# A change to a kernel

A Trainium2 kernel in raw Bass. Each change is traced through the code before it is run; then its result is given, and at the end why.

## The inputs

From the reference program:

~~~python
kernel_name = 'mk_sandwich_d1_jaxref_r8_2a0493'
~~~

The reference program's inputs, by name, type and shape:

~~~text
L0_attn_x: float32 [4, 512, 256]
L0_attn_Wq: float32 [2048, 256]
L0_attn_Wkv: float32 [256, 256]
L0_attn_Wkvh: float32 [32, 256]
L0_attn_Wg: float32 [32, 256]
L0_attn_Wout: float32 [256, 2048]
L0_ffn_router: float32 [256, 8]
L0_ffn_w_up_gate: float32 [8, 256, 352]
L0_ffn_w_down: float32 [8, 176, 256]
L0_ffn_shared_w_up_gate: float32 [256, 1408]
L0_ffn_shared_w_down: float32 [704, 256]
~~~

## The kernel

This version passes the check below. Parts that the changes do not touch are left out, as marked.

~~~python
from contextlib import ExitStack
import numpy as np
import concourse.bass as bass
from concourse import mybir
F32 = mybir.dt.float32
F32R = mybir.dt.float32r
BF16 = mybir.dt.bfloat16
U32 = mybir.dt.uint32
ALU = mybir.AluOpType
ACT = mybir.ActivationFunctionType
AX = mybir.AxisListType
P = 128
# ... lines 13 to 17 left out
S_BANKS = [[3], [2, 0], [1]]
# ... lines 19 to 23 left out
def decoder_layer(nc, x, wq, w0, wout, cos_t, sin_t, ident, causal, before, iota8,
                  router, w_up, w_dn, sw_up, sw_dn, out, dims):
    B, SEQ, H, D, E, NE, NS, CAP, HID, SHID = dims
# ... lines 27 to 30 left out
    UNITS = H * B
# ... lines 32 to 57 left out
    inv_dram = nc.dram_tensor("inverse_sums", [UNITS, SEQ], F32).ap()
# ... lines 59 to 62 left out
    with ExitStack() as ctx:
# ... lines 64 to 71 left out
        KB = 1024
        SLAB = 207 * KB
        ctx.enter_context(nc.sbuf_tensor("slab", [P, SLAB // 4], F32))
        def place(name, at, shape, dt=F32):
# ... lines 76 to 134 left out
        def tables_at(g, at):
            out = []
            for name, shape, dt in (("logit", [TPB, NE], F32), ("top", [TPB, NE], F32), ("top_at", [TPB, NE], U32),
                                    ("top_f", [TPB, NE], F32), ("oh", [2, TPB, NE], F32), ("pos_sb", [TPB, NE], F32),
                                    ("pos_oh", [2, TPB, NE], F32), ("slot", [2, TPB], F32), ("slot_in", [2, TPB], F32)):
# ... lines 140 to 142 left out
        VALUES = R2 + 32 * KB
        KEYS = R1 + 32 * KB
        tables, used = zip(tables_at(0, VALUES + 2 * KB), tables_at(1, KEYS + 4 * KB),
# ... lines 146 to 153 left out
        def split_view(n, at=0):
# ... lines 155 to 158 left out
        at = R2
# ... lines 160 to 169 left out
        at = R2 + 32 * KB
# ... lines 171 to 213 left out
        dve_c = sem("dve_c")
# ... lines 215 to 230 left out
        s_psum, max_ready, exp_ready, inv_ready = sem("s_psum"), sem("max_ready"), sem("exp_ready"), sem("inv_ready")
# ... lines 232 to 241 left out
        s_psum_g, s_silu, s_hid_ready, sy_psum, sy_taken = (
            sem("s_psum_g"), sem("s_silu"), sem("s_hid_ready"), sem("sy_psum"), sem("sy_taken"))
        logit_psum, logit_copied, token_psum = (
            sem("logit_psum"), sem("logit_copied"), sem("token_psum"))
        gap_ready, egap_ready, rows_known = sem("gap_ready"), sem("egap_ready"), sem("rows_known")
        chosen_ready, pos_psum, pos_taken, slots_ready = (
            sem("chosen_ready"), sem("pos_psum"), sem("pos_taken"), sem("slots_ready"))
        scattered = [sem("scattered0"), sem("scattered1"), sem("scattered_after")]
        token_taken = sem("token_taken")
        xg_in, up_in, dn_in = ([sem(f"{n}{r}") for r in range(2)] for n in ("xg_in", "up_in", "dn_in"))
        up_hi_ready, up_ready = sem("up_hi_ready"), sem("up_ready")
        xg_psum, xg_hi_ready, xg_ready = sem("xg_psum"), sem("xg_hi_ready"), sem("xg_ready")
        gu_psum, silu_ready, gu_free = sem("gu_psum"), sem("silu_ready"), sem("gu_free")
        pad_ready, hid_hi_ready, hid_ready = sem("pad_ready"), sem("hid_hi_ready"), sem("hid_ready")
        dn_hi_ready, dn_ready = sem("dn_hi_ready"), sem("dn_ready")
        yo_psum, yo_ready, yo_stored = sem("yo_psum"), sem("yo_ready"), sem("yo_stored")
        got_in = [sem(f"got_in{r}") for r in range(GR)]
        got_used = sem("got_used")
        out_ready = {"pool": sem("out_ready_pool"), "dve": sem("out_ready_dve")}
        stored = sem("stored")
        LAST_LN = [(b * TPB, (b + 1) * TPB) for b in range(B - 1)] + [(t, t + 2) for t in (TILES - 4, TILES - 2)]
        def tok(b):
            return slice(b * SEQ, (b + 1) * SEQ)
        def head(i):
            return i % H
        def batch(i):
            return i // H
        def back_step(b):
            return H * (b + 1) + 1
        WQ_FIRST = 2 * WCH
        WO_FIRST = 2
        def wq_part(h):
            return h // WCH if h < WQ_FIRST else h - WQ_FIRST + 2
        def wq_head(i):
            return i + WQ_FIRST if i + WQ_FIRST < H else None
        def wo_head(i):
            return i + WO_FIRST if i + WO_FIRST < H else None
        def y_tile(b, t):
            at = b * SEQ + t % 2 * E
            return y_back[:, t // 2, at:at + E]
        XG_BANKS = [(0, 0), (1, 1), (2, None)]
        XG_W = 4 * P
        def xg_src(bank):
            return ps[2][:, 0:EO * P].rearrange("p (o n) -> p o n", o=EO) if bank == 2 else ps[bank][:]
        def xg_dst(buf, o):
            return buf[:, :, XG_W:CAP] if o is None else buf[:, o, 0:XG_W]
        YO_BANKS = [(0, 2), (2, 2), (4, 1)]
        TURN_BANKS = [(4, 5), (6, 3), (7, 4), (6, 7)]
        GATE_BANK, KEY_BANK, VALUE_BANK = [2, 4, 5, 6], [1, 5, 6, 7], [7, 6, 7, 6]
        FACTOR_STEP = 7
        def turn_bank(b, o):
            return (1 if b < B - 1 else 0) + o
# ... lines 294 to 301 stand in the diff
            return [(b, i - route_step(b)) for b in range(ROUTED)]
        def quarter(n):
            return n % 2, n // 2 * 2
        def quarters(b, n):
            return B * EO + 4 * b + n
# ... lines 307 to 313 stand in the diff
        POS_AT = 384
        def logit_parts(g):
            return 2 * (g + 1) if g < ROUTED else ROUTED + g + 1
        def group_tiles(g):
            return slice(g * TPB, (g + 1) * TPB)
        def xn2_tile(t):
            b = t // TPB
            return xn2_first[b][:, t % TPB, :] if b < ROUTED else xn2_after[:, t, :]
        def sw_cols(part, i):
            g, w = 2 * P * i, SHW[part][i]
            return ((g, g + w), (g + w, g + 2 * w)) if SHG[part][i] == 2 else ((g, g + 2 * w),)
        def sh_products(j, i, n):
            part = j // B
            return part * B * sum(SHG[0]) + j % B * sum(SHG[part]) + sum(SHG[part][:i]) + n
        def three_pass(pe, psum, w_hi, w_lo, m_hi, m_lo):
            for o in range(EO):
                for j, (w, m) in enumerate(((w_hi, m_hi), (w_hi, m_lo), (w_lo, m_hi))):
                    last = pe.matmul(psum, w(o), m(o), start=(o == 0 and j == 0),
                                     stop=(o == EO - 1 and j == 2))
            return last
        block = ctx.enter_context(nc.Block())
        @block.sync
        def _(sp):
            sp.dma_start(x_sb[:, 0:2, :], x_v[0, :, 0:2, :]).then_inc(x_in[0], 16)
            sp.dma_start(w0_raw[:], w0).then_inc(w0_in, 16)
            sp.dma_start(id_f[:], ident).then_inc(id_in, 16)
            for b in range(1, B):
                sp.dma_start(x_sb[:, b * TPB:(b + 1) * TPB, :], x_v[b]).then_inc(x_in[b], 16)
            sp.dma_start(causal_f[:], causal).then_inc(consts_in, 16)
            sp.dma_start(iota_sb[:], iota8).then_inc(consts_in, 16)
            sp.dma_start(rt_raw[:], router).then_inc(consts_in, 16)
            sp.dma_start(before_f[:], before).then_inc(consts_in, 16)
            for c in range(1, WC):
                sp.dma_start(wq_raw[:, c * WCH:(c + 1) * WCH, :].rearrange("p h (o d) -> p h o d", o=EO),
                             wq[c * WCH:(c + 1) * WCH].rearrange("h p o d -> p h o d")).then_inc(wq_in[c], 16)
                if c == 1:
                    for d in range(WC):
                        sp.dma_start(wo_raw[:, d * WCH:(d + 1) * WCH, :],
                                     wout[d * WCH:(d + 1) * WCH].rearrange("h d e -> d h e")).then_inc(wo_in[d], 16)
            sp.wait_ge(hc_ready, 1)
            sp.dma_start(kvh_dram[0:2 * H, :], hc_t[0:2 * H, :]).then_inc(kvh_stored, 16)
            sp.wait_ge(kvh_stored, 16)
            def load_kh_row(i):
                if i >= 2:
                    sp.wait_ge(kh_ready, i - 1)
                row = batch(i) * 2 * H + head(i)
                sp.dma_start(kh_row[:, i % 2, :], kvh_dram[row:row + 1, :].to_broadcast([P, SEQ])) \
                    .then_inc(kh_row_in[i % 2], 16)
            def spread_inverse(i):
                sp.wait_ge(inv_ready, i + 1)
                sp.dma_start(inv_dram[i].rearrange("(t g c) -> g t c", t=NT, c=SQ),
                             inv_t[0:P:SQ, i % 2, :, :]).then_inc(inv_stored[i % 2], 16)
# ... lines 366 to 385 left out
            for i in range(UNITS):
# ... lines 387 to 392 left out
                if i + 5 < UNITS:
# ... lines 394 to 400 left out
                if i + 2 < UNITS:
                    spread_inverse(i + 2)
            sp.wait_ge(proj_psum, UNITS)
# ... lines 404 to 419 left out
            for b in range(ROUTED):
                sp.wait_ge(scattered[b], 2 * TPB * 16)
            sp.wait_ge(scattered[ROUTED], 2 * (TILES - ROUTED * TPB) * 16)
# ... lines 423 to 449 left out
        def _(act):
# ... lines 451 to 488 left out
            def values_of(b):
                act.wait_ge(v_psum, b + 1)
                act.copy(vp[:, b * TPB:(b + 1) * TPB, :], ps[VALUE_BANK[b]][:]).then_inc(v_ready, 1)
            def head_of_wq(h0, h1):
                act.wait_ge(wq_in[h0 // WCH], 16)
                act.copy(wq_hi[:, h0:h1, :, :].rearrange("p h o d -> p (h o d)"),
                         wq_raw[:, h0:h1, :].rearrange("p h n -> p (h n)")).then_inc(wq_hi_ready, 1)
            def head_of_wo(h):
                act.wait_ge(wo_in[h // WCH], 16)
                act.copy(wo_hi[:, h, :], wo_raw[:, h, :]).then_inc(wo_hi_ready, 1)
            def swap_q(i):
                act.wait_ge(q_psum, i + 1)
                if i:
                    act.wait_ge(q_ready, i)
                act.copy(q_sw[0:64, :], ps_qo[64:128, :])
                act.copy(q_sw[64:128, :], ps_qo[0:64, :]).then_inc(q_swapped, 1)
            def exps(i, groups=range(3)):
                for k in groups:
                    tiles = S_BANKS[k]
                    act.wait_ge(max_ready, 3 * i + (k + 1))
                    if i >= 2:
                        act.wait_ge(pt_psum, 3 * (i - 1))
                    for nt in tiles:
                        bank, at = s_slot(nt)
                        w = P * (nt + 1)
                        ins = act.activation(prob[:, i % 2, ROW_AT[nt]:ROW_AT[nt] + w], ps_s[bank][:, at:at + w], ACT.Exp,
                                             scale=-1.0, bias=neg_max[:, i % 2, nt:nt + 1], accum_out=row_sum[:, i % 2, nt:nt + 1])
                    ins.then_inc(exp_ready, 1)
            def first_turned(i):
                act.wait_ge(pt_psum, 3 * i + 1)
                if i >= 2:
                    act.wait_ge(o_psum, i - 1)
                col = batch(i) * H + head(i)
                act.activation(pt[:, i % 2, COL_AT[0]:COL_AT[0] + SEQ], ps_pt[0][:], ACT.Copy,
                               scale=vcol[:, 0, col:col + 1]).then_inc(pt_first_ready, 1)
            def head_of_keys(i):
                act.wait_ge(kh_scaled, i + 1 - PLAIN)
                if i >= 2:
                    act.wait_ge(s_psum, 3 * (i - 1))
                act.copy(k_hi[:, i % 2, :], kh_row[:, i % 2, :]).then_inc(kh_hi_ready, 1)
            def head_of_queries(i):
                act.wait_ge(q_sum_ready, i + 1 - PLAIN)
                if i >= 2:
                    act.wait_ge(s_psum, 3 * (i - 1))
                act.copy(q_hi[:, i % 2, :], q_sw[:]).then_inc(q_hi_ready, 1)
            def head_of_output(i):
                act.wait_ge(o_ready, i + 1)
                if i >= 2:
                    act.wait_ge(proj_psum, i - 1)
                act.copy(o_hi[:, i % 2, :], o_t[:]).then_inc(o_hi_ready, 1)
            def x_normed(b, tiles=range(TPB)):
                act.wait_ge(shift_ready, b + 1)
# ... lines 541 to 547 stand in the diff
                for t in tiles:
                    g = b * TPB + t
                    act.activation(xn2_tile(g), x_sb[:, g, :], ACT.Identity, scale=rstd[:, g:g + 1],
                                   bias=shift[:, g:g + 1]).then_inc(xn2_ready, 1)
            def head_of_quarter(b, n):
                o, t = quarter(n)
                act.wait_ge(xt_psum, quarters(b, n + 1))
                at = b * SEQ + t * P
                act.copy(xt_hi[:, o, at:at + 2 * P], ps_s[SPARE][:, SPARE_AT:SPARE_AT + 2 * P]).then_inc(xt_hi_ready, 1)
            def half_of_logits(b, half):
                act.wait_ge(logit_psum, 2 * b + half + 1)
                act.wait_ge(o_psum, H * (b + 2))
                act.copy(logit_rows[b][0:32, half * 2 * P:(half + 1) * 2 * P], ps_s[SPARE][0:32, SPARE_AT:SPARE_AT + 2 * P]) \
                    .then_inc(logit_copied, 1)
            def turned_head(b):
                for o in range(EO):
                    act.wait_ge(xt_psum, halves(b, o + 1))
                    act.copy(xt_hi[:, o, tok(b)], ps[turn_bank(b, o)][:]).then_inc(xt_hi_ready, 1)
            def silus(j, tiles=range(SH)):
                for i in tiles:
                    w = SHW[j // B][i]
                    act.wait_ge(s_psum_g, sh_products(j, i, 1))
                    act.activation(s_sg[0:w, i, :], ps[2 * i][0:w, :], ACT.Silu).then_inc(s_silu, 1)
            def logits_copied(g):
                act.wait_ge(logit_psum, logit_parts(g))
                act.copy(logit_rows[g][0:32, :], ps[LOGIT_BANK[g]][0:32, :]).then_inc(logit_copied, 1)
            def factors_as_columns(k):
                act.wait_ge(vcol_psum, k + 1)
                if k:
                    src = ps[5][:].rearrange("p (m b c) -> p m b c", m=TPB, b=B)[:, :, 1:, H:]
                    act.copy(vcol[:, :, H:].rearrange("p m (b h) -> p m b h", b=B - 1), src).then_inc(vcol_ready, 1)
                else:
                    src = ps[6][:, 0:TPB * 2 * H].rearrange("p (m c) -> p m c", m=TPB)[:, :, H:]
                    act.copy(vcol[:, :, 0:H], src).then_inc(vcol_ready, 1)
            std_of_first()
            act.activation(neg_max[:, 0, 0:1], eps_sb[:, 0:1], ACT.Sigmoid)
            act.wait_ge(w0_in, 16)
            act.copy(w0_hi[:], w0_raw[:]).then_inc(w0_hi_ready, 1)
            head_of_wq(0, WCH)
            head_of(0)
            gates_of(0)
            act.activation(neg_max[:, 0, 1:2], eps_sb[:, 0:1], ACT.Exp)
            normalize_x(1)
            swapped_keys(0)
            head_of(1)
            values_of(0)
            swap_q(0)
            gates_of(1)
            normalize_x(2)
            swapped_keys(1)
            values_of(1)
            swap_q(1)
# ... lines 600 to 614 left out
            for i in range(UNITS):
                if i + 3 < UNITS:
# ... lines 617 to 626 left out
                if i + 3 < UNITS:
# ... lines 628 to 630 left out
                if i == UNITS - 1:
                    turned_head(ROUTED)
# ... lines 633 to 635 left out
                if i + 2 < UNITS:
                    exps(i + 2, [0])
                if i + 3 < UNITS:
# ... lines 639 to 641 left out
                if i + 2 < UNITS:
                    exps(i + 2, [1, 2])
                if i == UNITS - 2:
                    x_normed(ROUTED)
                head_of_output(i)
                for b, n in routes(i):
                    if 0 <= n < 4:
                        head_of_quarter(b, n)
                    elif 4 <= n < 6:
# ... lines 651 to 656 left out
            logits_copied(ROUTED)
# ... lines 658 to 711 left out
        def _(pe):
# ... lines 713 to 740 left out
            def values(b):
                if b == 3:
                    pe.wait_ge(gate_copied, 4)
                for t in range(TPB):
                    ts = slice(b * SEQ + t * P, b * SEQ + (t + 1) * P)
                    ins = three_pass(pe, ps[VALUE_BANK[b]][:, t * P:(t + 1) * P], lambda o: xt_hi[:, o, ts],
                                     lambda o: xt_lo[:, o, ts], lambda o: w0_hi[:, o, P:2 * P], lambda o: w0_lo[:, o, P:2 * P])
# ... lines 748 to 767 left out
            def scores(i, groups=range(3)):
# ... lines 769 to 771 left out
                for k in groups:
                    tiles = S_BANKS[k]
                    if i:
                        pe.wait_ge(exp_ready, 3 * (i - 1) + (k + 1))
                    for nt in tiles:
# ... lines 777 to 780 left out
                        for j, (q_, k_) in enumerate(passes):
                            ins = pe.matmul(ps_s[bank][:, at:at + w], q_[:, r, qs], k_[:, r, 0:w],
                                            start=(nt == tiles[0] and j == 0),
                                            stop=(nt == tiles[-1] and j == len(passes) - 1))
# ... lines 785 to 803 left out
            def weigh_values(i):
                n = min(i + 4, UNITS)
                pe.wait_ge(q_swapped, n)
                pe.wait_ge(q_cos_ready, n)
                if i:
                    pe.wait_ge(o_ready, i)
                b = batch(i)
                for k, tiles in enumerate(PT_BANKS):
                    pe.wait_ge(pt_rest_ready, 2 * i + k) if k else pe.wait_ge(pt_first_ready, i + 1)
                    for mt in tiles:
                        cols = slice(COL_AT[mt], COL_AT[mt] + SEQ - mt * P)
                        ins = pe.matmul(ps_qo[:, mt * P:SEQ], vp[:, b * TPB + mt, :], pt[:, i % 2, cols],
                                        start=(mt == 0), stop=(mt == PT_BANKS[-1][-1]))
                ins.then_inc(o_psum, 1)
            def gather_output(i):
                h, b, r = head(i), batch(i), i % 2
                if h == 0 and b:
                    pe.wait_ge(y_taken, 2 * b)
                if b == 0:
                    pe.wait_ge(wo_ready, h + 1)
                pe.wait_ge(o_hi_ready, i + 1)
                for j, (w, o_) in enumerate(((wo_hi, o_hi), (wo_lo, o_hi), (wo_hi, o_lo))):
                    if j == 2:
                        pe.wait_ge(o_lo_ready, i + 1)
                    for t in range(TPB):
                        at = t % 2 * E
                        ins = pe.matmul(ps_acc[t // 2][:, at:at + E], o_[:, r, t * P:(t + 1) * P], w[:, h, :],
                                        start=(h == 0 and j == 0 and t % 2 == 0), stop=(h == H - 1 and j == 2 and t % 2 == 1))
                ins.then_inc(proj_psum, 1)
            def turn(b):
                pe.wait_ge(xn2_ready, (b + 1) * TPB)
                if b == ROUTED:
                    pe.wait_ge(exp_ready, 3 * UNITS)
                for o in range(EO):
                    for t in range(TPB):
                        ins = pe.transpose(ps[turn_bank(b, o)][:, t * P:(t + 1) * P],
                                           xn2_after[:, b * TPB + t, o * P:(o + 1) * P], id_f[:])
                    ins.then_inc(xt_psum, 1)
            def turn_quarter(b, n):
                o, t0 = quarter(n)
                pe.wait_ge(xn2_ready, b * TPB + t0 + 2)
                for t in range(t0, t0 + 2):
                    at = SPARE_AT + (t - t0) * P
                    ins = pe.transpose(ps_s[SPARE][:, at:at + P], xn2_first[b][:, t, o * P:(o + 1) * P], id_f[:])
                ins.then_inc(xt_psum, 1)
            def half_of_logits(b, half):
                pe.wait_ge(xt_lo_ready, quarters(b, 2 * half + 2))
                ts = slice(b * SEQ + half * 2 * P, b * SEQ + (half + 1) * 2 * P)
                three_pass(pe, ps_s[SPARE][0:32, SPARE_AT:SPARE_AT + 2 * P], lambda o: rt_hi[:, o, :],
                           lambda o: rt_lo[:, o, :], lambda o: xt_hi[:, o, ts], lambda o: xt_lo[:, o, ts]).then_inc(logit_psum, 1)
            def spare_free(i):
                for b, n in routes(i):
                    if 0 < n <= 4:
                        pe.wait_ge(xt_lo_ready, quarters(b, n))
                    elif 4 < n <= 6:
# ... lines 859 to 870 stand in the diff
                    elif 4 <= n < 6:
                        half_of_logits(b, n - 4)
                    elif n == TURN_LOGITS:
                        turn_logits(b)
                    elif n == POSITIONS:
                        positions(b)
            def logits(g):
                pe.wait_ge(xt_lo_ready, halves(g, EO))
                three_pass(pe, ps[LOGIT_BANK[g]][0:32, :], lambda o: rt_hi[:, o, :], lambda o: rt_lo[:, o, :],
                           lambda o: xt_hi[:, o, tok(g)], lambda o: xt_lo[:, o, tok(g)]).then_inc(logit_psum, 1)
            def turn_logits(g):
                pe.wait_ge(logit_copied, logit_parts(g))
                bank, at = TOKEN_AT[g]
                for t in range(TPB):
                    ins = pe.transpose(ps[bank][:, at + t * 32:at + (t + 1) * 32], logit_rows[g][0:32, t * P:(t + 1) * P],
                                       id_f[0:32, 0:32])
                ins.then_inc(token_psum, 1)
            def positions(g):
                pe.wait_ge(chosen_ready, g + 1)
                dst = ps[TOKEN_AT[g][0]][:, POS_AT:POS_AT + TPB * NE]
                pe.matmul(dst, before_b[:], chosen[g][:].rearrange("p e t -> p (e t)"), start=True, stop=False)
                pe.matmul(dst, ones_b[:], counts[g][:].rearrange("p e t -> p (e t)"), start=False, stop=True) \
                    .then_inc(pos_psum, 1)
            turn_x(0)
            gates(0)
            keys(0)
            values(0)
            turn_x(1)
            queries(0)
            gates(1)
            keys(1)
            values(1)
            pe.wait_ge(k_cos_ready, 1)
            pe.wait_ge(hc_ready, 1)
            scores(0)
            queries(1)
            turn_x(2)
            turn_factors(0)
            queries(2)
            gates(2)
            keys(2)
            values(2)
            scores(1)
            turn_x(3)
            queries(3)
            pe.wait_ge(gate_copied, 3)
            turn_probs(0, [0, 1])
            gates(3)
            keys(3)
            values(3)
            for i in range(UNITS):
                if i:
                    turn_probs(i, [0, 1])
                if i + 2 < UNITS:
# ... lines 925 to 927 left out
                if i + 2 < UNITS:
                    scores(i + 2, [2])
                if i == UNITS - 1:
                    turn(ROUTED)
# ... lines 932 to 939 left out
                if i + 4 < UNITS:
                    queries(i + 4)
            gather_output(UNITS - 1)
            def shared_up(j, tiles=range(SH)):
                c = j % B
                sw_hi, sw_lo = sw_hl[j // B]
                for i in tiles:
# ... lines 947 to 967 left out
            logits(ROUTED)
            shared_up(0, [0])
            pe.wait_ge(y_taken, 2 * B)
            turn_logits(ROUTED)
            shared_up(0, range(1, SH))
            positions(ROUTED)
            shared_up(1)
            pe.wait_ge(sdn_in, 16 * len(RUNS))
            pe.wait_ge(pos_taken, ROUTED + 1)
# ... lines 977 to 1010 left out
            def expert_down(e):
                pe.wait_ge(dn_ready, e + 1)
                for k, (t0, n) in enumerate(YO_BANKS):
# ... lines 1014 to 1016 left out
                    for q in range(n):
                        ts = slice((t0 + q) * P, (t0 + q + 1) * P)
                        dst = ps[6 + k % 2][:, q * E:(q + 1) * E]
                        pe.matmul(dst, hid_hi[:, ts], dn_hi, start=True, stop=False)
                        pe.matmul(dst, hid_hi[:, ts], dn_lo, start=False, stop=False)
                        pe.matmul(dst, hid_lo[:, ts], dn_hi, start=False, stop=False)
                        pe.matmul(dst, hid2_both[0:LO + H2, ts], dn2_both[0:LO + H2, :], start=False, stop=False)
                        ins = pe.matmul(dst, hid2_both[0:LO + H2, ts], dn2_lo[0:LO + H2, :], start=False, stop=True)
# ... lines 1025 to 1050 left out
        def _(dve):
# ... lines 1052 to 1063 left out
            def stats_of_x(b):
                ts = slice(b * TPB, (b + 1) * TPB)
# ... lines 1066 to 1073 left out
                if b:
                    done(ins)
                    dve.tensor_scalar(neg_mean[:, ts], mv[:, ts, 0], -1.0, None, ALU.mult)
                    dve.tensor_scalar(var_eps[:, ts], mv[:, ts, 1], EPS, None, ALU.add).then_inc(var_ready, 1)
# ... lines 1078 to 1166 left out
                    ins = dve.bn_aggr(mv[:, t, :], stats[:, t, :])
                return ins
            def variances(b):
                t0, t1 = b * TPB, (b + 1) * TPB
                done(mean_and_var(t0, t1))
                dve.tensor_scalar(var_eps[:, t0:t1], mv[:, t0:t1, 1], EPS, None, ALU.add).then_inc(var2_ready, 1)
            def stats_of_y(b):
                dve.wait_ge(y_taken, 2 * (b + 1))
                tile_stats(b * TPB, (b + 1) * TPB, lambda t: y_tile(b, t - b * TPB))
            def normalize_y(b, t):
                dve.wait_ge(rstd2_ready, 2 * b + 1)
                g = b * TPB + t
                dve.tensor_scalar(y_tile(b, t), y_tile(b, t), mv[:, g, 0:1], rstd[:, g:g + 1],
                                  ALU.subtract, ALU.mult).then_inc(y_n_ready, 1)
            def stats_of_x2(b):
                dve.wait_ge(x2_ready, 2 * b + (2 if b < B - 1 else 1))
                tile_stats(b * TPB, (b + 1) * TPB, lambda t: x_sb[:, t, :])
            def shift_of(ts, shift):
                dve.scalar_tensor_tensor(shift[:, ts], mv[:, ts, 0], -1.0, rstd[:, ts], ALU.mult, ALU.mult) \
                    .then_inc(shift_ready, 1)
            def scale_x2(b):
                dve.wait_ge(rstd2_ready, 2 * b + 2)
                shift_of(slice(b * TPB, (b + 1) * TPB), shift)
            def rest_of_turned(b):
                for o in range(EO):
                    dve.wait_ge(xt_hi_ready, halves(b, o + 1))
                    dve.tensor_tensor(xt_lo[:, o, tok(b)], ps[turn_bank(b, o)][:], xt_hi[:, o, tok(b)].bitcast(F32),
                                      ALU.subtract).then_inc(xt_lo_ready, 1)
            def split_shared(n):
                sw_hi, sw_lo = sw_hl[n]
                dve.wait_ge(sw_in, 16 * EO * RUNS_IN[n])
                dve.tensor_copy(sw_hi, sw_raw[n]).then_inc(sw_split_hi, 1)
                dve.wait_ge(sw_split_hi, n + 1)
                dve.tensor_tensor(sw_lo, sw_raw[n], sw_hi.bitcast(F32), ALU.subtract).then_inc(sw_split, 1)
            def first_scaled_keys(i):
                dve.wait_ge(kh_row_in[i], 16)
                dve.wait_ge(kt_ready, 1)
                dve.tensor_tensor(kh[:, i, :], kt[:, tok(0)], kh_row[:, i, :], ALU.mult).then_inc(kh_ready, 1)
            def rest_of_quarter(b, n):
                o, t = quarter(n)
                dve.wait_ge(xt_hi_ready, quarters(b, n + 1))
                at = b * SEQ + t * P
                dve.tensor_tensor(xt_lo[:, o, at:at + 2 * P], ps_s[SPARE][:, SPARE_AT:SPARE_AT + 2 * P],
                                  xt_hi[:, o, at:at + 2 * P].bitcast(F32), ALU.subtract).then_inc(xt_lo_ready, 1)
            def best_experts(g):
                logit, top, top_at = tables[g][0:3]
                dve.wait_ge(token_psum, g + 1)
                bank, at = TOKEN_AT[g]
                turned = ps[bank][:, at:at + TPB * 32].rearrange("p (t c) -> p t c", t=TPB)
                done(dve.tensor_copy(logit[:], turned[:, :, 0:NE]))
                dve.sem_inc(token_taken, 1)
# ... lines 1218 to 1228 stand in the diff
                done(dve.tensor_copy(top_f[:], top_at[:]))
                for k in range(2):
# ... lines 1231 to 1236 stand in the diff
                                             chosen[g][:].rearrange("p e t -> p (e t)"), 0.0, ALU.mult, ALU.add)
                if g:
                    done(ins)
# ... lines 1240 to 1247 stand in the diff
                                     ps[TOKEN_AT[g][0]][:, POS_AT:POS_AT + TPB * NE].rearrange("p (e t) -> p e t", e=NE)))
                dve.sem_inc(pos_taken, 1)
                for k in range(2):
# ... lines 1251 to 1264 stand in the diff
            stats_of_x(1)
            products_of_gates(0)
            dve.wait_ge(rope_in, 32)
            scaled_gates(0)
            sums_of_gates(0)
            cos_of_keys(0)
            rest_of(1)
            cos_q(0)
            stats_of_x(2)
            first_scaled_keys(0)
            cos_of_keys(1)
            stats_of_x(3)
            dve.wait_ge(consts_made, 1)
            maxima(0)
            cos_q(1)
            first_scaled_keys(1)
            rest_of(2)
            cos_q(2)
            cos_of_keys(2)
            inverses(0)
            rest_of_keys(2)
            maxima(1)
            rest_of(3)
            dve.wait_ge(vcol_ready, 1)
            for h in range(WO_FIRST):
                rest_of_wo(h)
            for i in range(UNITS):
                if i == 3:
                    products_of_gates(1)
                if i == 4:
                    scaled_gates(1)
                if i == 5:
                    sums_of_gates(1)
                if i + 1 < UNITS:
                    inverses(i + 1)
                for b in range(B - 1):
                    n = i - back_step(b)
                    if n == 0:
                        take_back(b)
                    if n == 1:
                        stats_of_y(b)
                    if n == 2 or n == 9:
                        variances(b)
                    if 3 <= n < 3 + TPB:
                        normalize_y(b, n - 3)
                    if n == 8:
                        stats_of_x2(b)
                    if n == 11:
                        scale_x2(b)
                for b, n in routes(i):
                    if 1 <= n < 5:
                        rest_of_quarter(b, n - 1)
                    elif n == TURN_LOGITS + 1:
                        if b:
# ... lines 1319 to 1327 stand in the diff
                    cos_q(i + 3)
                rest_turned(i)
                if i == 0:
                    cos_of_keys(B - 1)
                if i + 2 < UNITS:
                    maxima(i + 2)
                if i == UNITS - 1:
                    rest_of_turned(ROUTED)
                divide_output(i)
                if i == 0:
                    dve.wait_ge(kt_ready, B)
                if i + 3 < UNITS:
                    rest_of_keys(i + 3)
                if i == UNITS - 3:
                    dve.wait_ge(q_psum, UNITS)
                    dve.wait_ge(kh_ready, UNITS)
                    dve.wait_ge(scattered[0], 2 * TPB * 16)
                    split_shared(0)
            def shared_hidden(j, tiles=range(SH)):
                for i in tiles:
                    w, n = SHW[j // B][i], SHG[j // B][i]
                    ups = ps[2 * i + 1][0:w, :] if n == 2 else ps[2 * i][w:2 * w, :]
                    dve.wait_ge(s_silu, j * SH + i + 1)
                    dve.wait_ge(s_psum_g, sh_products(j, i, n))
                    dve.tensor_tensor(s_hid[0:w, j % 2, i, :], s_sg[0:w, i, :], ups, ALU.mult).then_inc(s_hid_ready, 1)
            def shared_sum(j, halves=range(2)):
                for half in halves:
                    dve.wait_ge(sy_psum, 2 * j + half + 1)
                    t = (j % B) * TPB + 2 * half
                    dst = y_sb[:, t:t + 2, :].rearrange("p t e -> p (t e)")
                    dve.tensor_tensor(dst, ps[6 + half][:], dst, ALU.add).then_inc(sy_taken, 1)
            take_back(B - 1)
            stats_of_y(B - 1)
# ... lines 1361 to 1367 stand in the diff
            find_slots(ROUTED)
            shared_hidden(0, range(2, SH))
            dve.wait_ge(y_n_ready, TPB * B)
            done(dve.tensor_tensor(x_sb[:, (B - 1) * TPB:, :].rearrange("p (o t) e -> p o (t e)", o=EO),
                                   x_sb[:, (B - 1) * TPB:, :].rearrange("p (o t) e -> p o (t e)", o=EO),
                                   y_back[:, :, tok(B - 1)], ALU.add))
            dve.sem_inc(x2_ready, 1)
            stats_of_x2(B - 1)
            variances(B - 1)
            shared_hidden(1, [0, 1])
            scale_x2(B - 1)
# ... lines 1379 to 1385 stand in the diff
            shared_hidden(3)
            dve.wait_ge(egap_ready, 1)
            done(dve.tensor_scalar(den[:], egap[:], 1.0, None, ALU.add))
            done(dve.reciprocal(cw[:, 0, :], den[:]))
            done(dve.tensor_tensor(cw[:, 1, :], cw[:, 0, :], egap[:], ALU.mult))
            done(dve.tensor_tensor(cw[:], cw[:], keep[:], ALU.mult))
            def expert_rest(e):
                for k, (bank, o) in enumerate(XG_BANKS):
                    dve.wait_ge(xg_hi_ready, 3 * e + (k + 1))
                    dve.tensor_tensor(xg_dst(xg_lo, o), xg_src(bank), xg_dst(xg_hi, o).bitcast(F32),
                                      ALU.subtract).then_inc(xg_ready, 1)
            def expert_steps(e0, last):
                for r in range(2):
                    e = e0 + r
                    for c in range(2):
                        m = 2 * e + c
                        cs = slice(c * HC, (c + 1) * HC)
                        dve.wait_ge(silu_ready, 2 * m + 1)
                        dve.wait_ge(gu_psum, 3 * m + 2)
                        dve.tensor_tensor(hid[:, c, :], sg[:, c, :], ps[4][:, 0:HC], ALU.mult).then_inc(gu_free, 1)
                        dve.wait_ge(gu_free, 2 * m + 3)
                        dve.tensor_copy(hid_hi[:, cs], hid[:, c, :]).then_inc(hid_hi_ready, 1)
                        dve.wait_ge(hid_hi_ready, 2 * m + 1)
                        dve.tensor_tensor(hid_lo[:, cs], hid[:, c, :], hid_hi[:, cs].bitcast(F32),
                                          ALU.subtract).then_inc(hid_ready, 1)
                        dve.wait_ge(silu_ready, 2 * m + 2)
                        dve.tensor_tensor(hid2[0:H2, c, :], sg2[0:H2, c, :], ps[5][64:64 + H2, 0:HC],
                                          ALU.mult).then_inc(gu_free, 1)
                        dve.wait_ge(gu_free, 2 * m + 4)
                        dve.tensor_copy(hid2_both[0:H2, cs], hid2[0:H2, c, :]).then_inc(hid_hi_ready, 1)
                        dve.wait_ge(hid_hi_ready, 2 * m + 2)
                        dve.tensor_tensor(hid2_both[LO:LO + H2, cs], hid2[0:H2, c, :],
                                          hid2_both[0:H2, cs].bitcast(F32), ALU.subtract).then_inc(hid_ready, 1)
                    if not (last and r == 1):
                        expert_rest(e + 1)
            dve.sem_inc(gu_free, 2)
            dve.memset(dn2_lo[0:LO + H2, :].bitcast(F32), 0.0).then_inc(pad_ready, 1)
            dve.memset(hid2_both[32:LO, :].bitcast(F32), 0.0).then_inc(pad_ready, 1)
            dve.wait_ge(pad_ready, 2)
            expert_rest(0)
            with dve.Fori(0, NE // 2 - 1) as pair:
                expert_steps(pair * 2, False)
            expert_steps(NE - 2, True)
            split_shared(1)
            def routed_sum(pair):
                for k in range(2):
                    for t in range(2 * pair, 2 * pair + 2):
                        g = 4 * pair + 2 * k + t % 2
                        dve.wait_ge(got_in[g % GR], 16 * (g // GR + 1))
                        if k == 1:
                            dve.wait_ge(got_used, g - 1)
# ... lines 1437 to 1444 left out
            def piece_scale(n):
                ts = slice(*LAST_LN[n])
                dve.wait_ge(std2_ready, n + 1)
                done(dve.reciprocal(rstd[:, ts], std[:, ts]))
                shift_of(ts, out_shift)
# ... lines 1450 to 1472 left out
        def _(pool):
# ... lines 1474 to 1484 left out
            def inverse_std(b):
                ts = slice(b * TPB, (b + 1) * TPB)
                pool.wait_ge(var_ready, b + 1)
                pool.tensor_tensor(rstd[:, ts], var_eps[:, ts], neg_half[:], ALU.pow).then_inc(rstd_ready, 1)
                pool.wait_ge(rstd_ready, b)
                pool.tensor_tensor(shift[:, ts], neg_mean[:, ts], rstd[:, ts], ALU.mult).then_inc(xshift_ready, 1)
# ... lines 1491 to 1531 left out
            def inverse_std2(b, k):
                pool.wait_ge(var2_ready, 2 * b + k + 1)
                ts = slice(b * TPB, (b + 1) * TPB)
                pool.tensor_tensor(rstd[:, ts], var_eps[:, ts], neg_half[:], ALU.pow).then_inc(rstd2_ready, 1)
            def scatter(b, m):
                t, k = b * TPB + m // 2, m % 2
                pool.indirect_dma_start(
                    xg_dram[:, :], bass.IndirectOffsetOnAxis(ap=at_in[:, k, t:t + 1], axis=0), xn2_tile(t),
                    None, bounds_check=NE * CAP - 1, oob_is_err=False).then_inc(scattered[min(b, ROUTED)], 16)
# ... lines 1541 to 1565 left out
            for i in range(UNITS):
                if i:
                    rest_of_output(i - 1)
                if i + 3 < UNITS:
# ... lines 1570 to 1581 left out
                for b in range(ROUTED):
                    scatters(b, i)
                if i + 3 < UNITS:
# ... lines 1585 to 1587 left out
            rest_of_output(UNITS - 1)
            for b in range(ROUTED):
                scatters(b, UNITS)
            inverse_std2(B - 1, 0)
            for b in range(ROUTED, B):
                pool.wait_ge(slots_ready, b + 1)
                for m in range(2 * TPB):
                    if b == ROUTED and m == TPB:
# ... lines 1596 to 1617 left out
            pool.wait_ge(scattered[ROUTED], 2 * (TILES - ROUTED * TPB) * 16)
            pool.wait_ge(rows_known, B)
# ... lines 1620 to 1631 left out
def kernel(**inputs):
# ... lines 1633 to 1639 left out
    B, SEQ, E = x.shape
    D = wkv.shape[0] // 2
    H = wq.shape[0] // D
# ... lines 1643 to 1656 left out
    tiles = [(i, min(128, SHID - i)) for i in range(0, SHID, 128)]
    sug = _np.stack([rows(_np.concatenate([sw_ug[:, q + n * SHID + i:q + n * SHID + i + w]
                                           for i, w in tiles for q in (0, J)], axis=1)) for n in range(NS)])
    sdn = _np.zeros((128, NS, len(tiles), E), x.dtype)
    for n in range(NS):
        for a, (i, w) in enumerate(tiles):
# ... lines 1663 to 1694 left out
~~~

## The check

Each version is built for the chip and then run in the instruction-level simulator with its race detector on. The run must end, and the outputs must be finite and agree with the reference within bounds. A version can fail by a data race, a semaphore race, a deadlock, NaN or inf, wrong values, a read of memory that it has not written, or a refusal by the build. The simulator fills memory that was never written with NaN and refuses most reads of bytes that still belong to an earlier tile. The race detector takes semaphore waits and drains, with what follows from them, as order. Queue order serves between TensorE's matmuls and transposes, except in the row-tile case below; on another engine it does not order a compute instruction's write after an earlier compute instruction's read, whatever the distance. It also counts as data races, when nothing orders them, two engines on one PSUM bank and 32-partition quadrant, reads included; two matmuls from different row tiles of one tiling mode into one bank and quadrant; and two Pool instructions in which different Q7 cores both read or both write the same 16 partitions, the cores being counted from each operand's start partition. A wait on an engine's compute instruction covers its earlier compute instructions. Most reads of SBUF or PSUM bytes last written under another tensor's name are refused, padding included.

## Change 1, to the kernel above

~~~diff
--- before.py
+++ after.py
@@ -294,8 +294,8 @@
         ROUTED = 2
         SPARE = S_BANKS.index([1])
         SPARE_AT = 2 * P
-        TURN_LOGITS, POSITIONS = 6, 9
-        SCATTER_AT = [11, 13, 14, 15, 16, 17, 18, 19]
+        TURN_LOGITS, POSITIONS, SLOTS = 6, 11, 13
+        SCATTER_AT = [15, 16, 17, 18, 19, 20, 22, 23]
         def route_step(b):
             return back_step(b) + 13
         def routes(i):
@@ -307,7 +307,7 @@
         def halves(b, n):
             return quarters(ROUTED, 0) + (b - ROUTED) * EO + n
         def scatters_of(b, i):
-            at = [route_step(b) + n for n in SCATTER_AT]
+            at = [UNITS if b else route_step(b) + n for n in SCATTER_AT]
             return [m for m in range(2 * TPB) if at[m] == i or (i == UNITS and at[m] >= UNITS)]
         LOGIT_BANK = [None, None, 4, 6]
         TOKEN_AT = [(3, SPARE_AT), (3, SPARE_AT), (6, 0), (7, 0)]
@@ -541,7 +541,7 @@
                 if b == 0:
                     act.wait_ge(kh_scaled, 2 * H - PLAIN)
                 elif b == 1:
-                    act.wait_ge(rows_known, 1)
+                    act.wait_ge(rows_known, 1) if tiles[0] >= 2 else act.wait_ge(token_psum, 1)
                     act.wait_ge(o_psum, 2 * H)
                 else:
                     act.wait_ge(q_psum, UNITS)
@@ -859,12 +859,12 @@
                         pe.wait_ge(logit_copied, 2 * b + n - 4)
                     elif n == TURN_LOGITS + 1:
                         pe.wait_ge(token_taken, b + 1)
-                    elif n == POSITIONS + 1:
+                    elif n == SLOTS + 1:
                         pe.wait_ge(pos_taken, b + 1)
             def route_piece(i):
                 spare_free(i)
                 for b, n in routes(i):
-                    if 0 <= n < 10 and i + 2 < UNITS:
+                    if 0 <= n <= POSITIONS and i + 2 < UNITS:
                         pe.wait_ge(exp_ready, 3 * (i + 2))
                     if 0 <= n < 4:
                         turn_quarter(b, n)
@@ -1218,11 +1218,13 @@
                 for t in range(TPB):
                     ins = dve.max(top[:, t, :], logit[:, t, :])
                 done(ins)
+            def their_numbers(g):
+                logit, top, top_at = tables[g][0:3]
                 for t in range(TPB):
                     ins = dve.max_index(top_at[:, t, :], top[:, t, :], logit[:, t, :])
                 done(ins)
-            def choose(g):
-                logit, top, top_at, top_f, oh = tables[g][0:5]
+            def as_columns(g):
+                top, top_at, top_f, oh = tables[g][1:5]
                 ins = dve.tensor_tensor(gap[:, group_tiles(g)], top[:, :, 1], top[:, :, 0], ALU.subtract)
                 if g == B - 1:
                     ins.then_inc(gap_ready, 1)
@@ -1231,6 +1233,8 @@
                     ins = dve.tensor_tensor(oh[:, k, :, :], iota_sb[:].unsqueeze(1).to_broadcast([P, TPB, NE]),
                                             top_f[:, :, k:k + 1].to_broadcast([P, TPB, NE]), ALU.is_equal)
                 done(ins)
+            def count_chosen(g):
+                oh = tables[g][4]
                 done(dve.tensor_tensor(chosen[g][:].rearrange("p e t -> p t e"), oh[:, 0, :, :], oh[:, 1, :, :], ALU.add))
                 ins = dve.tensor_tensor_scan(counts[g][:].rearrange("p e t -> p (e t)"),
                                              same_expert[:].rearrange("p e t -> p (e t)"),
@@ -1240,8 +1244,13 @@
                     ins = dve.tensor_tensor(counts[g][:], counts[g][:],
                                             counts[g - 1][:, :, TPB - 1:TPB].to_broadcast([P, NE, TPB]), ALU.add)
                 ins.then_inc(chosen_ready, 1)
-            def find_slots(g):
-                top_f, oh, pos_sb, pos_oh, slot, slot_in = tables[g][3:]
+            def choose(g):
+                best_experts(g)
+                their_numbers(g)
+                as_columns(g)
+                count_chosen(g)
+            def take_positions(g):
+                oh, pos_sb, pos_oh = tables[g][4:7]
                 ts = group_tiles(g)
                 dve.wait_ge(pos_psum, g + 1)
                 done(dve.tensor_copy(pos_sb[:].rearrange("p t e -> p e t"),
@@ -1251,14 +1260,25 @@
                     ins = dve.tensor_tensor(pos_oh[:, k, :, :], oh[:, k, :, :], pos_sb[:], ALU.mult)
                 done(ins)
                 done(dve.tensor_reduce(pos[:, :, ts], pos_oh[:], AX.X, ALU.add))
+            def slots_to_fill(g):
+                top_f, oh, pos_sb, pos_oh, slot, slot_in = tables[g][3:]
+                ts = group_tiles(g)
                 expert_of = top_f[:, :, 0:2].rearrange("p t k -> p k t")
                 dve.scalar_tensor_tensor(slot[:], expert_of, float(CAP), pos[:, :, ts], ALU.mult, ALU.add)
                 done(dve.tensor_scalar(keep[:, :, ts], pos[:, :, ts], float(CAP), None, ALU.is_lt))
                 done(dve.scalar_tensor_tensor(slot_in[:], keep[:, :, ts], -SKIP, slot[:], ALU.mult, ALU.add))
                 dve.tensor_scalar(at_in[:, :, ts], slot_in[:], SKIP, None, ALU.add).then_inc(slots_ready, 1)
+            def slots_to_read(g):
+                top_f = tables[g][3]
+                ts = group_tiles(g)
+                expert_of = top_f[:, :, 0:2].rearrange("p t k -> p k t")
                 done(dve.tensor_scalar(pos[:, :, ts], pos[:, :, ts], float(CAP - 1), None, ALU.min))
                 dve.scalar_tensor_tensor(at_out[:, :, ts], expert_of, float(CAP), pos[:, :, ts], ALU.mult, ALU.add) \
                     .then_inc(rows_known, 1)
+            def find_slots(g):
+                take_positions(g)
+                slots_to_fill(g)
+                slots_to_read(g)
             stats_of_x(0)
             normalize_first()
             rest_of(0)
@@ -1319,9 +1339,19 @@
                             dve.wait_ge(kh_scaled, 3 * H - PLAIN)
                         best_experts(b)
                     elif n == TURN_LOGITS + 2:
-                        choose(b)
-                    elif n == POSITIONS + 1:
-                        find_slots(b)
+                        their_numbers(b)
+                    elif n == TURN_LOGITS + 3:
+                        as_columns(b)
+                    elif n == TURN_LOGITS + 4:
+                        count_chosen(b)
+                    elif n == SLOTS:
+                        take_positions(b)
+                    elif n == SLOTS + 1:
+                        slots_to_fill(b)
+                        if b:
+                            slots_to_read(b)
+                    elif n == SLOTS + 2 and b == 0:
+                        slots_to_read(b)
                 if i > 1 and wo_head(i - 2) is not None:
                     rest_of_wo(wo_head(i - 2))
                 if i + 3 < UNITS:
@@ -1361,7 +1391,6 @@
             variances(B - 1)
             for t in range(TPB):
                 normalize_y(B - 1, t)
-            best_experts(ROUTED)
             choose(ROUTED)
             dve.wait_ge(scattered[1], 2 * TPB * 16)
             shared_hidden(0, [0, 1])
@@ -1379,7 +1408,6 @@
             shared_hidden(1, range(2, SH))
             rest_of_turned(B - 1)
             shared_hidden(2, [0])
-            best_experts(B - 1)
             choose(B - 1)
             shared_hidden(2, range(1, SH))
             find_slots(B - 1)
~~~

### Trace

1. The hunks, in order.
   - Constants: POSITIONS 9→11, new SLOTS=13, and SCATTER_AT moved to 15..23.
   - `scatters_of`: batch 1's scatters all go to UNITS.
   - ACT `x_normed(1)`: `rows_known` 1 becomes `token_psum` 1 for tiles starting below 2.
   - PE `spare_free`: the `pos_taken` wait moves from n=POSITIONS+1 to n=SLOTS+1.
   - PE `route_piece`: the `exp_ready` wait covers n up to 11.
   - DVE: `best_experts`, `choose` and `find_slots` are cut into pieces (tables, `chosen`, `counts`, `pos`, `at_in`, `at_out`).
   - DVE loop: pieces at n=7, 8, 9, 10, 13, 14, and for b=0 15. The tail calls drop `best_experts`, now inside `choose`.

2. Numbers. `ps[5]` viewed as (m b c) with m=4, B=4, c=2H filling 512 columns gives H=16 and UNITS=64. So route_step(0)=17+13=30 and route_step(1)=46. Batch 0: count at i=40, positions at 41, take at 43, fill at 44, read at 45. Batch 1: 56, 57, 59, 60, 60. The last trip is i=63, n=17, so every piece of both batches runs.

3. Are the split functions' operands right? `tables[g][1:5]` is top, top_at, top_f, oh. `[4:7]` is oh, pos_sb, pos_oh. `[3:]` is top_f through slot_in, and `tables[g][4]` is oh. The order inside each chain and every `done` stay. `slots_to_read` overwrites `pos`, whose earlier reader `slot` precedes the `done` on `keep`. `count_chosen(1)` reads `counts[0]`, written at i=40. No fault in these pieces.

4. Semaphore totals. `slots_ready`, `rows_known`, `token_taken`, `pos_taken` and `chosen_ready` still rise once per batch, in batch order. `chosen_ready` 1 comes from DVE step 40, and PE needs it at step 41. DVE step 40 needs `inverses(41)`, hence exps(41), issued at ACT step 39. No cycle is visible.

5. Does `x_normed(1)` overwrite live tables? Tables 0 start at VALUES+2 KB. Two xn2 tiles of 256 fp32 take 2 KB, the same size as one row of `logit_rows` (512 fp32). `token_psum` 1 says `turn_logits(0)` has read `logit_rows[0]`; tiles from 2 on keep `rows_known` 1, after all table reads. The placement of `xn2_first` and the calls for b=1 are left out, so this fits but is not proved. `scale_x2(1)` runs at DVE step 33+11=44 and `rows_known` rises at step 45. DVE step 45 waits for exps(46) from ACT step 44, so only an `x_normed` ahead of those exps would cycle, and that call is not printed.

6. Scatters. Batch 0's begin at i=45, after `slots_ready` at DVE step 44. `split_shared(0)` at i=61 still waits `scattered[0]` for all eight. Batch 1's run at `scatters(b, UNITS)`. The DVE wait on `scattered[1]` after `choose(ROUTED)` needs Pool to go through `rest_of_output(63)`, whose input DVE finished in the loop. That closes.

7. Who shares bank 3? SPARE is score group 2 (tile 1, 256 columns). The spare half holds quarters, logits, tokens at 256..383 and positions at 384..415 (TOKEN_AT bank 3, POS_AT 384). The scores use the same bank and all quadrants. The Trainium skill's PSUM page says that different columns of one bank and quadrant still collide between engines, so order must hold for the whole bank.

8. How was that order kept before? DVE step i first does `inverses(i+1)`, which needs row sums of exps(i+1), then the route read, and only later `maxima(i+2)`. PE issues `scores(i+2, [2])` behind `exp_ready` 3(i+1)+3, again exps(i+1). Both engines are thus released by the same event, and only `spare_free(i)` separates them. Rest of quarter n-1 is read at DVE step n, and `spare_free` waits `quarters(b, n)` at n. The token is read at n=7, and `token_taken` is awaited at n=7. The old positions were read at n=10, and `pos_taken` was awaited at n=10. Each reader's own step holds the PE back.

9. The new positions. `elif n == SLOTS: take_positions(b)` reads at n=13. `elif n == SLOTS + 1: pe.wait_ge(pos_taken, b + 1)` waits at n=14. At i=43, `spare_free(43)` matches no branch and `route_piece` issues nothing. PE goes to `scores(45, [2])` behind `exp_ready` 3·44+3=135. DVE passes `inverses(44)` on that same 135 and runs `done(dve.tensor_copy(pos_sb...))` out of bank 3. PE writes bank 3, DVE reads it, and the printed lines show no order between them. The first wait on `pos_taken` is at i=44, one scores group too late.

10. Could another wait order them? Keys for unit 45 are made by `rest_of_keys(i + 3)` at DVE step 42, and the queries for 45 are also earlier. `weigh_values(43)` waits `pt_rest_ready` from `rest_turned(43)`, which follows the take, but would order it only if issued before `scores(45, [2])`. `turn_probs(43, [2])` could do so too, if it waited for DVE's read of the middle group. Lines 925 to 927 and 932 to 939 are left out. If either wait did come first, the old `spare_free` waits on `token_taken` and `pos_taken` would have been redundant, so that order is unlikely.

11. Are the positions' values safe at n=12 and 13? The start matmul of the scores clears only bits, not data, in columns 384..415, so the values survive. The hazard is purely the concurrent access. PE `positions` at n=11 waits exps(i+1) through the widened `n <= POSITIONS`, so that write is ordered against ACT. DVE's `maxima(i+1)` is behind it through `max_ready`.

12. Same check for b=1: take at i=59, `scores(61, [2])` still exists, and `pos_taken` 2 is awaited at i=60. The same gap occurs a second time.

13. Weighing. Operands, tables and counts hold. The one open place is the bank 3 read at n=SLOTS against a wait at SLOTS+1, which gives an unordered PE write and DVE read on one bank and quadrant. It is met first at i=43. The reservation is the left-out PE loop order. The forecast is a data race.

Verdict before the run: it fails with a data race (chance of passing: 27 in 100).

### Result

The version failed with a data race.

~~~text
PsumBankConflict: PSUM bank conflict (core 0): PE WRITE(ps3) and the earlier DVE READ(ps3) both use PSUM bank 3, partitions 0-31, and nothing orders them: the earlier instruction is DVE instruction #869 and engine PE is only synchronized with DVE instructions through #866.
Prior Instruction I-9848 : DVE TensorCopy wait:S[pos_psum]>=1 out=[dt.float32@pos_sb0_98_set:[[32, 128], [1, 8], [8, 4]]] in=[dt.float32@ps3_set+384:[[512, 128], [1, 32]]]  update:S[dve_c]++1
Current Instruction I-6194 :  PE Matmult wait:S[exp_ready]>=135 out=[dt.float32@ps3_set:[[512, 128], [1, 256]]] in=[dt.float32r@k_hi_58_set+512:[[1024, 128], [1, 256]], dt.float32r@q_hi_57_set+640:[[1024, 128], [1, 128]]] start_tensor_calc=True stop_tensor_calc=False tile_size=(128, 128) tile_position=(0, 0) 
~~~

## Trying a fix

Step 9 found this fault. DVE #869 is `take_positions(0)` reading `ps3_set+384` at i=43; the PE matmul behind `exp_ready` 135 is `scores(45, [2])`, which DVE orders only through #866. The wait on `pos_taken` must stand at SLOTS, the step of the read. Step 12's second batch needs the same line.

~~~diff
--- before.py
+++ after.py
@@ -860,5 +860,5 @@
                     elif n == TURN_LOGITS + 1:
                         pe.wait_ge(token_taken, b + 1)
-                    elif n == SLOTS + 1:
+                    elif n == SLOTS:
                         pe.wait_ge(pos_taken, b + 1)
             def route_piece(i):
~~~

`spare_free(43)` and `spare_free(59)` now hold PE until the positions are copied, ahead of the next group 2 scores. The copy needs only the matmuls of n=11 and `exps(i+1)`, both from earlier PE steps, so no cycle shows. The remaining risk is a fault hidden so far: the `x_normed(1)` calls are left out, and their later `rows_known` or the overlap of the first two tiles with tables could still race or deadlock. Chance of passing: 80 in 100.

The patched version passed the check.

The run confirms that the moved wait ends the race and brings no deadlock or wrong value; the patched version was not run on a chip. It cures: the order comes from `pos_taken`, which rises after the copy. Where PE calls `route_piece` in its trip is left out, so that the moved wait stands ahead of `scores(i + 2, [2])` rests on the passing run and not on printed lines. It gives up any overlap of PE's later work in trips 43 and 59 with that copy. "both from earlier PE steps" is false for `exps(i+1)`: `def exps` is ACT code, and ACT issues `exps(i + 2, [0])` one trip earlier.

## Why change 1 failed

The deciding rule is the check's: two engines on one PSUM bank and 32-partition quadrant need an order between them, reads included, even where the columns differ. The Trainium skill's PSUM page agrees: a TensorE write and a VectorE read there at once raise PSUM_COLLISION and mostly give the reader wrong data. A chip would be harmed whenever the two overlap; how often is not run.

Before the change, `find_slots` and the wait both sat at POSITIONS+1 = 10, the same trip.

The trace in hindsight. The forecast was right, by the reported cause. Steps 8 and 9 decide it and hold. Recounted: H=16, route_step 30 and 46, take at 43 and 59, wait at 44 and 60. Step 10 rested on left-out PE lines and a guess; the message settles it for trip 43. Step 12's second gap, at trip 59, was not run alone; the same repaired line closes it, since the wait then falls at n=13 for both batches. The `x_normed(1)` overlay and order in step 5 stood on left-out lines. The patched version keeps that code, so the simulator run found no fault there; a chip is not run.

To carry over. When pipeline pieces move to other trips, check for each PSUM read that a wait, or a chain of waits, orders it before another engine's next access to the same bank and quadrant, even where the columns differ. A wait that stands one trip after that access comes too late.
